# A change to a kernel

A Trainium2 kernel in Tile for eight cores. Each change is traced through the code before it is run; then its result is given, and at the end why.

## The inputs

From the reference program:

~~~python
kernel_name = 'mk_cond_resid_d1_seqx_r2_45fdf4'
_drawn_inputs = setup_float32
def setup_float32(seed: int=0):
    np.random.seed(seed)
    _w = jnp.asarray
    def _rec_inputs():
        import jax
        import jax.numpy as jnp
        _rk = jax.random.key(0)
        x = -0.000125 + 0.9999 * jax.random.normal(jax.random.fold_in(_rk, 1), (32, 512, 512), jnp.float32)
        _lenS = 512 - jax.random.randint(jax.random.fold_in(_rk, 7), (32,), 0, max(1, 512 // 4) + 1, jnp.int32)
        _lenS2 = 512 - jax.random.randint(jax.random.fold_in(_rk, 8), (32,), 0, max(1, 512 // 4) + 1, jnp.int32)
        cond_1024 = -0.00493535 + 1.00056 * jax.random.normal(jax.random.fold_in(_rk, 11), (32, 512), jnp.float32)
        return (x, cond_1024)
    x, cond_1024 = _rec_inputs()
    def _L0_cond_setup():
        import jax, jax.numpy as jnp
        import numpy as np
        import math
        N, T, D, H = (64, 256, 512, 512)
        key = jax.random.key(0)
        k1, k2, k3, k4 = jax.random.split(key, 4)
        x = jax.random.normal(k1, (N, T, D), dtype=jnp.float32)
        h0 = jax.random.normal(k2, (N, H), dtype=jnp.float32)
        Wx = jax.random.normal(k3, (D, 4 * H), dtype=jnp.float32) / math.sqrt(D)
        Wh = jax.random.normal(k4, (H, 4 * H), dtype=jnp.float32) / math.sqrt(H)
        b = jnp.zeros((4 * H,), dtype=jnp.float32)
        return {'x': x, 'h0': h0, 'Wx': Wx, 'Wh': Wh, 'b': b}
    _L0_cond_all = _L0_cond_setup()
    _L0_cond_in = {k: v for k, v in _L0_cond_all.items() if k in ('Wx', 'Wh', 'b')}
    del _L0_cond_all
    return {'x': x, 'cond_1024': cond_1024, 'L0_cond_Wx': _L0_cond_in['Wx'], 'L0_cond_Wh': _L0_cond_in['Wh'], 'L0_cond_b': _L0_cond_in['b']}
def setup_float32(seed=0):
    import zlib
    import numpy as np
    out = dict(_drawn_inputs(seed))
    spreads = {'L0_cond_b': (0.0, 0.1)}
    factors = {}
    for name, (base, spread) in spreads.items():
        noise = np.random.default_rng([zlib.crc32(name.encode()), seed]).standard_normal(out[name].shape)
        drawn = base * np.exp(spread * noise) if base else spread * noise
        out[name] = jnp.asarray(drawn.astype(out[name].dtype))
    for name, factor in factors.items():
        out[name] = (out[name] * factor).astype(out[name].dtype)
    return out
def setup_inputs():
    return {k: jnp.asarray(v).astype(jnp.bfloat16) for k, v in setup_float32(0).items()}
~~~

## The kernel

This version passes the check below.

~~~python
from contextlib import ExitStack
import concourse.bass as bass
from concourse import mybir
from concourse.masks import make_identity
BF = mybir.dt.bfloat16
F32 = mybir.dt.float32
AF = mybir.ActivationFunctionType
OP = mybir.AluOpType
ET = mybir.EngineType
GROUPS = [[0], [1, 2], [3]]
CHUNK_GROUP = {j: g for g, js in enumerate(GROUPS) for j in js}
GATE = [2, 0, 1, 3]
SB = 16
XB = 32
def input_shard_spec():
    b = ("core_a", "core_b", "hbm")
    return {"x": (b, None, None), "cond_1024": (b, None)}
def plan(T, queues):
    P, ODUE, GAP = 26.7, 400, 200
    arrive = {(0, k): 0.0 for k in range(4)}
    free = {"PE": 0.0, "ACT": 0.0, "DVE": 0.0}
    left, pend, wait, done, log = {}, [], [], {}, []
    hold_bank, reads = {}, {}
    low = {"ACT": [], "DVE": []}
    queues = [list(q) for q in queues]
    def add(t):
        for j in range(4):
            g = CHUNK_GROUP[j]
            for k in range(4):
                for s in range(4):
                    key = ("o" if s == 0 else "a", t, g)
                    left[key] = left.get(key, 0) + 1
                    pend.append((t * 1e5 + g * GAP + (ODUE if s == 0 else 0), k, t, j, s, key))
        pend.sort()
    add(0)
    steps = 1
    def put(q):
        _, _, dur, task = q.pop(0)
        log.append((free["PE"], ("fill", task)))
        if task[0] == "tr":
            e, h = ("ACT", 158) if task[1] == "x" else ("DVE", 203)
            low[e].append((free["PE"] + dur + 205, h, ("low",) + task[1:]))
        free["PE"] += dur
    def room(q):
        return q and q[0][0] < steps and (q[0][3][0] != "tr" or len(low["ACT"]) + len(low["DVE"]) < 2)
    while True:
        best = None
        for x in pend:
            a = arrive.get((x[2], x[1]))
            if a is None or reads.get(x[5][2], 0):
                continue
            m = max(free["PE"], a, hold_bank.get(x[5][2], 0))
            if best is None or m < best[1] - 1e-9:
                best = ("PE", m, x)
        cand = [best] if best else []
        for e in ("ACT", "DVE"):
            ws = [w for w in wait if w[0] == e]
            m = 1e30
            if ws:
                m = min(max(free[e], w[1]) for w in ws)
                cand.append((e, m, min((w for w in ws if max(free[e], w[1]) <= m + 1e-9), key=lambda w: w[2])))
            if low[e]:
                r, h, task = low[e][0]
                if max(free[e], r) + h <= m:
                    cand.append((e, max(free[e], r), (e, r, h, task)))
        if not cand:
            break
        e, m, x = min(cand, key=lambda c: c[1])
        if e == "PE":
            for q in queues:
                while room(q) and m - free["PE"] >= 0.6 * q[0][2]:
                    put(q)
            m = max(m, free["PE"])
            pend.remove(x)
            free["PE"] = m + P
            _, k, t, j, s, key = x
            log.append((m, ("mm", t, j, s, k)))
            left[key] -= 1
            if left[key] == 0:
                reads[key[2]] = reads.get(key[2], 0) + 1
                wait.append(("ACT", m + 200, t * 1e5 + (0 if key[0] == "a" else 300), ("sig",) + key))
            if steps < T and t == steps - 1 and k == 3:
                add(steps)
                steps += 1
                for q in queues:
                    while room(q) and q[0][1] < steps:
                        put(q)
        elif x[3][0] == "low":
            low[e].pop(0)
            log.append((m, x[3]))
            free[e] = m + x[2]
        else:
            wait.remove(x)
            kind, z, t, g = x[3]
            js = GROUPS[g]
            n = 4 * len(js)
            log.append((m, x[3]))
            if kind == "sig":
                reads[g] -= 1
                h = 51 + (3 * n if z == "a" else n) / 1.2
                hold_bank[g] = m + h + 174
                if z == "a":
                    wait.append(("DVE", m + h + 152, t * 1e5 + 1, ("op1", z, t, g)))
                else:
                    done["o", t, g] = m + h + 152
            elif kind == "op1":
                h = 69 + 2 * n / 0.96
                wait.append(("DVE", m + h + 127, t * 1e5 + 0.5, ("op2", z, t, g)))
            elif kind == "op2":
                h = 69 + n / 0.96
                wait.append(("ACT", m + h + 128, t * 1e5, ("tanh", z, t, g)))
            elif kind == "tanh":
                h = 93 + n / 1.2
                done["t", t, g] = m + h + 142
            else:
                h = 69 + n / 0.96
                for j in js:
                    arrive[t + 1, j] = m + h + 149
            free[e] = m + h
            if kind in ("sig", "tanh") and ("o", t, g) in done and ("t", t, g) in done:
                wait.append(("DVE", max(done.pop(("o", t, g)), done.pop(("t", t, g))), t * 1e5, ("h", z, t, g)))
    rest = [("fill", f[3]) for q in queues for f in q]
    return [y for _, _, y in sorted((a, i, y) for i, (a, y) in enumerate(log))], rest
def kernel(tc, ins, outs):
    nc = tc.nc
    x, cond, Wx, Wh, bvec = (ins[k] for k in ("x", "cond_1024", "L0_cond_Wx", "L0_cond_Wh", "L0_cond_b"))
    out = outs[0]
    B, T, D = x.shape
    NX = T // XB
    with ExitStack() as es:
        cp = es.enter_context(tc.tile_pool(name="const", bufs=1))
        wp = es.enter_context(tc.tile_pool(name="work", bufs=3))
        op = es.enter_context(tc.tile_pool(name="outp", bufs=3))
        gp = es.enter_context(tc.tile_pool(name="gates", bufs=2, space=bass.MemoryType.PSUM))
        tp = es.enter_context(tc.tile_pool(name="tps", bufs=2, space=bass.MemoryType.PSUM))
        wx = cp.tile([128, 4, 2048], BF, name="wx")
        wh = cp.tile([128, 4, 2048], BF, name="wh")
        xn = cp.tile([128, NX, 512], BF, name="xn")
        xT = [cp.tile([128, 4, XB, 4], BF, name=f"xT{i}") for i in range(NX)]
        h0 = cp.tile([128, 4, 4], BF, name="h0")
        hist = [cp.tile([128, 4, XB, 4], BF, name=f"hist{i}") for i in range(NX)]
        ident = cp.tile([128, 128], BF, name="ident")
        biasT = cp.tile([128, 128], BF, name="biasT")
        c0 = cp.tile([4, 512], BF, name="c0")
        def load_x(i):
            nc.sync.dma_start(out=xn[:, i], in_=x[:, i * XB:(i + 1) * XB, :].rearrange("b t d -> t b d"))
        load_x(0)
        for k in range(4):
            nc.sync.dma_start(out=wx[:, k], in_=Wx[k * 128:(k + 1) * 128, :])
        nc.scalar.dma_start(out=c0[:], in_=cond[:, :])
        nc.gpsimd.memset(biasT[:], 0.0)
        for s in range(4):
            nc.scalar.dma_start(out=biasT[s * 4:(s + 1) * 4, :], in_=bvec[GATE[s] * 512:(GATE[s] + 1) * 512].rearrange("(j m) -> j m", m=128))
        for k in range(4):
            nc.scalar.dma_start(out=wh[:, k], in_=Wh[k * 128:(k + 1) * 128, :])
        for i in range(1, NX):
            load_x(i)
        make_identity(nc, ident[:])
        inds = []
        for gi, js in enumerate(GROUPS):
            nj = len(js)
            ind = cp.tile([128, SB, 4, nj, 4], BF, name=f"ind{gi}")
            for a, j in enumerate(js):
                src = ident[:, j:j + 13:4].unsqueeze(1).unsqueeze(3).to_broadcast([128, SB, 4, 4])
                nc.vector.tensor_copy(out=ind[:, :, :, a, :], in_=src)
            nc.vector.tensor_scalar_mul(ind[:, :, 3], ind[:, :, 3], 2.0)
            inds.append(ind)
        for k in range(4):
            nc.vector.tensor_scalar_mul(wx[:, k, 1536:2048], wx[:, k, 1536:2048], 2.0)
        for k in range(4):
            nc.vector.tensor_scalar_mul(wh[:, k, 1536:2048], wh[:, k, 1536:2048], 2.0)
        for k in range(4):
            pt = tp.tile([128, 128], BF, name="pt")
            nc.tensor.transpose(pt[:, 0:4], c0[:, k * 128:(k + 1) * 128], ident[:4, :4])
            nc.vector.tensor_copy(out=h0[:, k, :], in_=pt[:, 0:4])
        pts = {}
        def transpose(z, i, k):
            pts[z, i, k] = tp.tile([128, 128], BF, name="pt")
            src = xn[:, i, k * 128:(k + 1) * 128] if z == "x" else hist[i][:, k].rearrange("p t b -> p (t b)")
            nc.tensor.transpose(pts[z, i, k][:], src, ident[:])
        ys = {}
        def finish(z, i, k):
            pt = pts.pop((z, i, k))
            if z == "x":
                nc.scalar.copy(xT[i][:, k], pt[:].rearrange("p (t b) -> p t b", b=4))
                return
            if k == 0:
                ys[i] = op.tile([128, 512], BF, name="y")
            y = ys[i]
            nc.vector.tensor_tensor(out=y[:, k * 128:(k + 1) * 128], in0=pt[:], in1=xn[:, i, k * 128:(k + 1) * 128], op=OP.add)
            if k == 3:
                every = op.tile([128, 8, 512], BF, name="every")
                with tc.collective(replica_groups=[list(range(8))], shared_outs=[every[:]], sems=1) as cc:
                    (recv,) = cc.sems
                    cc.remote_dma_broadcast_einops(every[:], y[:], remote_sem=recv, repeat="R p f -> S p R f")
                    cc.wait_inc(recv, 16, acquire=[every[:]])
                for r in range(8):
                    q = nc.scalar if i == NX - 1 and r % 2 else nc.sync
                    q.dma_start(out=out[r * B:(r + 1) * B, i * XB:(i + 1) * XB, :].rearrange("b t d -> t b d"), in_=every[:, r])
        for k in range(4):
            transpose("x", 0, k)
            finish("x", 0, k)
        S, TH, UV = {}, {}, {}
        for gi, js in enumerate(GROUPS):
            n = 4 * len(js)
            s = wp.tile([128, 5 * n], F32, name=f"S{gi}")
            nc.vector.memset(s[:, 4 * n:5 * n], 0.5)
            S[0, gi] = s
        blocks = {}
        def psum(bk, gi):
            if (bk, gi) not in blocks:
                blocks[bk, gi] = gp.tile([128, SB, 4, len(GROUPS[gi]), 4], F32, name=f"ps{gi}")
            return blocks[bk, gi]
        def fill_list(bk):
            r = []
            for gi, js in enumerate(GROUPS):
                w = 4 // len(js)
                r += [("bias", bk, gi, t) for t in range(0, SB, w)]
                r += [("x", bk, gi, s, a, k) for s in range(4) for a in range(len(js)) for k in range(4)]
            return r
        def fill(f):
            bk, gi = f[1], f[2]
            ps = psum(bk, gi)
            js = GROUPS[gi]
            if f[0] == "bias":
                t, w = f[3], 4 // len(js)
                nc.tensor.matmul(ps[:, t:t + w], biasT[:], inds[gi][:, t:t + w], start=(t == 0), stop=False, skip_group_check=True)
            else:
                s, a, k = f[3:]
                col = GATE[s] * 512 + js[a] * 128
                nc.tensor.matmul(ps[:, :, s, a, :], wx[:, k, col:col + 128], xT[bk * SB // XB][:, k, bk * SB % XB:bk * SB % XB + SB, :],
                                 start=False, stop=False, skip_group_check=True)
        def mm(t, j, s, k):
            gi = CHUNK_GROUP[j]
            a = GROUPS[gi].index(j)
            col = GATE[s] * 512 + j * 128
            nc.tensor.matmul(psum(t // SB, gi)[:, t % SB, s, a, :], wh[:, k, col:col + 128], hist[(t - 1) // XB][:, k, (t - 1) % XB] if t else h0[:, k],
                             start=False, stop=(k == 3), skip_group_check=True)
        def step(kind, z, t, gi):
            js = GROUPS[gi]
            nj = len(js)
            n = 4 * nj
            s = S[t, gi]
            if kind == "sig":
                ps = psum(t // SB, gi)
                if z == "a":
                    nc.scalar.activation(s[:, n:4 * n], ps[:, t % SB, 1:4], AF.Sigmoid)
                else:
                    nc.scalar.activation(s[:, 0:n], ps[:, t % SB, 0], AF.Sigmoid)
            elif kind == "op1":
                UV[gi] = wp.tile([128, 2 * n], F32, name=f"uv{gi}")
                nc.vector.scalar_tensor_tensor(UV[gi][:], s[:, 3 * n:5 * n], 0.5, s[:, n:3 * n], OP.subtract, OP.mult)
            elif kind == "op2":
                S[t + 1, gi] = wp.tile([128, 5 * n], F32, name=f"S{gi}")
                nc.vector.scalar_tensor_tensor(S[t + 1, gi][:, 4 * n:5 * n], UV[gi][:, 0:n], 0.5, UV[gi][:, n:2 * n], OP.add, OP.add)
            elif kind == "tanh":
                TH[gi] = wp.tile([128, n], F32, name=f"th{gi}")
                nc.scalar.activation(TH[gi][:], S[t + 1, gi][:, 4 * n:5 * n], AF.Tanh, bias=-1.0, scale=2.0)
            else:
                nc.vector.tensor_tensor(out=hist[t // XB][:, js[0]:js[0] + nj, t % XB], in0=s[:, 0:n], in1=TH[gi][:], op=OP.mult)
        NB = T // SB
        fills = []
        for bk in range(1, NB):
            fl = fill_list(bk)
            for i, f in enumerate(fl):
                fills.append(((bk - 1) * SB + 1, (bk - 1) * SB + 2 + (i * (SB - 3)) // len(fl), 53.4, f))
        trs = [((i - 2) * XB + 6 * k, (i - 2) * XB + 6 * k + 6, 107, ("tr", "x", i, k)) for i in range(1, NX) for k in range(4)]
        trs += [((i + 1) * XB + 3 + 6 * k, (i + 1) * XB + 9 + 6 * k, 107, ("tr", "y", i, k)) for i in range(NX) for k in range(4)]
        trs.sort()
        with tc.manual_schedule(engines={ET.PE, ET.Activation, ET.DVE}):
            for f in fill_list(0):
                fill(f)
            order, rest = plan(T, [fills, trs])
            for task in order:
                if task[0] == "fill":
                    (transpose if task[1][0] == "tr" else fill)(*(task[1][1:] if task[1][0] == "tr" else task[1:]))
                elif task[0] == "mm":
                    mm(*task[1:])
                elif task[0] == "low":
                    finish(*task[1:])
                else:
                    step(*task)
            for _, f in rest:
                transpose(*f[1:])
                finish(*f[1:])
~~~

## The check

Each version is built for the chip and then run in the instruction-level simulator with its race detector on. The run must end, and the outputs must be finite and agree with the reference within bounds. A version can fail by a data race, a semaphore race, a deadlock, NaN or inf, wrong values, a read of memory that it has not written, or a refusal by the build. The simulator fills memory that was never written with NaN and refuses most reads of bytes that still belong to an earlier tile. Tile gives a tile its slot at its first write; tiles of one tag take their slots in the order in which the code first writes them, while other ready work may be reordered; a deadlock over slots is found when the kernel is built.

## Change 1, to the kernel above

~~~diff
--- before.py
+++ after.py
@@ -7,119 +7,161 @@
 AF = mybir.ActivationFunctionType
 OP = mybir.AluOpType
 ET = mybir.EngineType
-GROUPS = [[0], [1, 2], [3]]
-CHUNK_GROUP = {j: g for g, js in enumerate(GROUPS) for j in js}
 GATE = [2, 0, 1, 3]
-SB = 16
+CB = 32
+WIN = CB // 4
 XB = 32
+ORDER = [
+    (0.5140, -1), (0.6030, 10), (0.6038, 6), (0.6847, 26), (0.6915, 14), (0.7910, 9), (0.8450, 15), (0.9115, 5),
+    (0.9322, 11), (0.9747, 7), (0.9749, 8), (0.9758, 4), (0.9773, 13), (0.9891, 16), (0.9915, 12), (1.0018, 3),
+    (1.0366, 0), (1.1933, 25), (1.1956, 27), (1.2505, 24), (1.2992, 1), (1.3007, 2), (1.3008, 22), (1.3010, 21),
+    (1.3091, 23), (1.3173, 20), (1.4497, 30), (1.4587, 28), (1.4597, 29), (1.4604, -1), (1.4711, 31), (1.5068, -1),
+    (1.5703, -1), (1.5712, 19), (1.5934, 17), (1.6000, 18), (1.6000, -1),
+]
 def input_shard_spec():
     b = ("core_a", "core_b", "hbm")
     return {"x": (b, None, None), "cond_1024": (b, None)}
-def plan(T, queues):
-    P, ODUE, GAP = 26.7, 400, 200
+def block_of(t, j):
+    e = WIN * (j + 1)
+    return (0, 0) if t < e else (1 + (t - e) // CB, e + (t - e) // CB * CB)
+def plan(T, fills, trs):
+    P, N, L = 26.7, 4, 1e30
+    seq = []
+    for t in range(T):
+        for pos, e in ORDER:
+            if t == 0 and e >= 0 and e % 4 < 3:
+                pos = -1 + 0.1 * (e % 4) + 0.01 * (e // 16) + 0.001 * (e // 4 % 4)
+            seq.append((t + pos, t, e))
+    seq.sort()
     arrive = {(0, k): 0.0 for k in range(4)}
-    free = {"PE": 0.0, "ACT": 0.0, "DVE": 0.0}
-    left, pend, wait, done, log = {}, [], [], {}, []
-    hold_bank, reads = {}, {}
+    c_at = {(0, g): 0.0 for g in range(4)}
+    left, sig_end, o_at, th_at, a_at = {}, {}, {}, {}, {}
+    pe = act = dve = 0.0
+    wait = {"ACT": [], "DVE": []}
     low = {"ACT": [], "DVE": []}
-    queues = [list(q) for q in queues]
-    def add(t):
-        for j in range(4):
-            g = CHUNK_GROUP[j]
-            for k in range(4):
-                for s in range(4):
-                    key = ("o" if s == 0 else "a", t, g)
-                    left[key] = left.get(key, 0) + 1
-                    pend.append((t * 1e5 + g * GAP + (ODUE if s == 0 else 0), k, t, j, s, key))
-        pend.sort()
-    add(0)
-    steps = 1
-    def put(q):
-        _, _, dur, task = q.pop(0)
-        log.append((free["PE"], ("fill", task)))
+    log = []
+    fills, trs = list(fills), list(trs)
+    ip = 0
+    def bank_ready(t, o, g):
+        m = 0.0
+        for tt, oo in ((t, 1 - o), (t - 1, 0), (t - 1, 1)):
+            if tt >= 0 and left.get((tt, oo, g), 1) == 0:
+                e = sig_end.get((tt, oo, g))
+                if e is None:
+                    return None
+                m = max(m, e)
+        return m
+    def put(task):
+        nonlocal pe
+        log.append((pe, ("fill", task)))
+        d = 53.4
         if task[0] == "tr":
-            e, h = ("ACT", 158) if task[1] == "x" else ("DVE", 203)
-            low[e].append((free["PE"] + dur + 205, h, ("low",) + task[1:]))
-        free["PE"] += dur
-    def room(q):
-        return q and q[0][0] < steps and (q[0][3][0] != "tr" or len(low["ACT"]) + len(low["DVE"]) < 2)
+            d = 107
+            q, h = ("ACT", 158) if task[1] == "x" else ("DVE", 203)
+            low[q].append((pe + d + 205, h, ("low",) + task[1:]))
+        pe += d
+    def fill_ok(f, now):
+        if f[0] > tcur:
+            return False
+        e = f[0] - 1
+        return e < 0 or all(sig_end.get((e, o, (f[2][2] - 1) % 4), L) <= now + 30 for o in (0, 1))
+    tcur = 0
     while True:
-        best = None
-        for x in pend:
-            a = arrive.get((x[2], x[1]))
-            if a is None or reads.get(x[5][2], 0):
-                continue
-            m = max(free["PE"], a, hold_bank.get(x[5][2], 0))
-            if best is None or m < best[1] - 1e-9:
-                best = ("PE", m, x)
-        cand = [best] if best else []
-        for e in ("ACT", "DVE"):
-            ws = [w for w in wait if w[0] == e]
-            m = 1e30
-            if ws:
-                m = min(max(free[e], w[1]) for w in ws)
-                cand.append((e, m, min((w for w in ws if max(free[e], w[1]) <= m + 1e-9), key=lambda w: w[2])))
-            if low[e]:
-                r, h, task = low[e][0]
-                if max(free[e], r) + h <= m:
-                    cand.append((e, max(free[e], r), (e, r, h, task)))
+        cand = []
+        if ip < len(seq):
+            _, t, e = seq[ip]
+            if e < 0:
+                cand.append((pe, 0, "PE", None))
+            else:
+                a = arrive.get((t, e % 4))
+                if a is not None:
+                    r = bank_ready(t, e // 16, e // 4 % 4)
+                    if r is not None:
+                        cand.append((max(pe, a, r), 0, "PE", None))
+        for q, free in (("ACT", act), ("DVE", dve)):
+            m = L
+            if wait[q]:
+                w = min(wait[q], key=lambda w: (max(free, w[0]), w[0]))
+                m = max(free, w[0])
+                cand.append((m, 1, q, w))
+            if low[q]:
+                r, h, task = low[q][0]
+                if max(free, r) + h <= m:
+                    cand.append((max(free, r), 2, q, low[q][0]))
         if not cand:
             break
-        e, m, x = min(cand, key=lambda c: c[1])
-        if e == "PE":
-            for q in queues:
-                while room(q) and m - free["PE"] >= 0.6 * q[0][2]:
-                    put(q)
-            m = max(m, free["PE"])
-            pend.remove(x)
-            free["PE"] = m + P
-            _, k, t, j, s, key = x
-            log.append((m, ("mm", t, j, s, k)))
-            left[key] -= 1
-            if left[key] == 0:
-                reads[key[2]] = reads.get(key[2], 0) + 1
-                wait.append(("ACT", m + 200, t * 1e5 + (0 if key[0] == "a" else 300), ("sig",) + key))
-            if steps < T and t == steps - 1 and k == 3:
-                add(steps)
-                steps += 1
-                for q in queues:
-                    while room(q) and q[0][1] < steps:
-                        put(q)
-        elif x[3][0] == "low":
-            low[e].pop(0)
-            log.append((m, x[3]))
-            free[e] = m + x[2]
+        m, cls, q, x = min(cand, key=lambda c: c[:2])
+        if q == "PE":
+            _, t, e = seq[ip]
+            ip += 1
+            tcur = max(tcur, t)
+            if e < 0:
+                pe = m
+                npend = len(low["ACT"]) + len(low["DVE"])
+                if trs and trs[0][0] <= t and npend == 0:
+                    put(trs.pop(0)[2])
+                elif fills and fill_ok(fills[0], m):
+                    put(fills.pop(0)[2])
+                last = ip >= len(seq) or all(y[2] >= 0 or y[1] > t for y in seq[ip:ip + 40])
+                while last and fills and fills[0][1] <= t and fill_ok(fills[0], 1e29):
+                    put(fills.pop(0)[2])
+                continue
+            o, g = e // 16, e // 4 % 4
+            n = 1 if o else 3
+            for s in ((0,) if o else (1, 2, 3)):
+                log.append((m, ("mm", t, g, s, e % 4)))
+            pe = m + n * P
+            left[t, o, g] = left.get((t, o, g), 4) - 1
+            if left[t, o, g] == 0:
+                wait["ACT"].append((m + (n - 1) * P + 200, ("sig", o, t, g)))
+            continue
+        if cls == 2:
+            low[q].pop(0)
+            log.append((m, x[2]))
+            if q == "ACT":
+                act = m + x[1]
+            else:
+                dve = m + x[1]
+            continue
+        wait[q].remove(x)
+        log.append((m, x[1]))
+        kind, o, t, g = x[1]
+        if kind == "sig":
+            h = 51 + (1 if o else 3) * N / 1.2
+            sig_end[t, o, g] = m + h + 174
+            if o:
+                o_at[t, g] = m + h + 152
+            else:
+                a_at[t, g] = m + h + 152
+                if (t, g) in c_at:
+                    wait["DVE"].append((max(a_at[t, g], c_at[t, g]), ("op1", 0, t, g)))
+        elif kind == "op1":
+            h = 69 + 2 * N / 0.96
+            wait["DVE"].append((m + h + 127, ("op2", 0, t, g)))
+        elif kind == "op2":
+            h = 69 + N / 0.96
+            wait["ACT"].append((m + h + 135, ("tanh", 0, t, g)))
+        elif kind == "tanh":
+            h = 51 + N / 1.2
+            th_at[t, g] = m + h + 137
+        elif kind == "dup":
+            h = 51 + N / 1.2
+            c_at[t + 1, g] = m + h + 152
+            if (t + 1, g) in a_at:
+                wait["DVE"].append((max(a_at[t + 1, g], c_at[t + 1, g]), ("op1", 0, t + 1, g)))
         else:
-            wait.remove(x)
-            kind, z, t, g = x[3]
-            js = GROUPS[g]
-            n = 4 * len(js)
-            log.append((m, x[3]))
-            if kind == "sig":
-                reads[g] -= 1
-                h = 51 + (3 * n if z == "a" else n) / 1.2
-                hold_bank[g] = m + h + 174
-                if z == "a":
-                    wait.append(("DVE", m + h + 152, t * 1e5 + 1, ("op1", z, t, g)))
-                else:
-                    done["o", t, g] = m + h + 152
-            elif kind == "op1":
-                h = 69 + 2 * n / 0.96
-                wait.append(("DVE", m + h + 127, t * 1e5 + 0.5, ("op2", z, t, g)))
-            elif kind == "op2":
-                h = 69 + n / 0.96
-                wait.append(("ACT", m + h + 128, t * 1e5, ("tanh", z, t, g)))
-            elif kind == "tanh":
-                h = 93 + n / 1.2
-                done["t", t, g] = m + h + 142
-            else:
-                h = 69 + n / 0.96
-                for j in js:
-                    arrive[t + 1, j] = m + h + 149
-            free[e] = m + h
-            if kind in ("sig", "tanh") and ("o", t, g) in done and ("t", t, g) in done:
-                wait.append(("DVE", max(done.pop(("o", t, g)), done.pop(("t", t, g))), t * 1e5, ("h", z, t, g)))
-    rest = [("fill", f[3]) for q in queues for f in q]
+            h = 69 + N / 0.96
+            arrive[t + 1, g] = m + h + 149
+            if t + 1 < T:
+                wait["ACT"].append((m + h + 129, ("dup", 0, t, g)))
+        if q == "ACT":
+            act = m + h
+        else:
+            dve = m + h
+        if kind in ("sig", "tanh") and (t, g) in o_at and (t, g) in th_at:
+            wait["DVE"].append((max(o_at.pop((t, g)), th_at.pop((t, g))), ("h", 0, t, g)))
+    assert ip == len(seq) and not fills
+    rest = [y[2] for y in trs]
     return [y for _, _, y in sorted((a, i, y) for i, (a, y) in enumerate(log))], rest
 def kernel(tc, ins, outs):
     nc = tc.nc
@@ -127,150 +169,163 @@
     out = outs[0]
     B, T, D = x.shape
     NX = T // XB
+    oblocks = [(i * XB, XB) for i in range(NX - 1)]
+    for n in (16, 8, 4, 4):
+        oblocks.append((oblocks[-1][0] + oblocks[-1][1], n) if oblocks else (0, n))
     with ExitStack() as es:
         cp = es.enter_context(tc.tile_pool(name="const", bufs=1))
         wp = es.enter_context(tc.tile_pool(name="work", bufs=3))
         op = es.enter_context(tc.tile_pool(name="outp", bufs=3))
-        gp = es.enter_context(tc.tile_pool(name="gates", bufs=2, space=bass.MemoryType.PSUM))
-        tp = es.enter_context(tc.tile_pool(name="tps", bufs=2, space=bass.MemoryType.PSUM))
+        gp = es.enter_context(tc.tile_pool(name="gates", bufs=5, space=bass.MemoryType.PSUM))
+        qp = es.enter_context(tc.tile_pool(name="cells", bufs=1, space=bass.MemoryType.PSUM))
+        tp = es.enter_context(tc.tile_pool(name="tps", bufs=1, space=bass.MemoryType.PSUM))
         wx = cp.tile([128, 4, 2048], BF, name="wx")
         wh = cp.tile([128, 4, 2048], BF, name="wh")
         xn = cp.tile([128, NX, 512], BF, name="xn")
-        xT = [cp.tile([128, 4, XB, 4], BF, name=f"xT{i}") for i in range(NX)]
+        xo = cp.tile([64, 4, 512], BF, name="xo")
+        xT = cp.tile([128, 4, T * 4], BF, name="xT")
         h0 = cp.tile([128, 4, 4], BF, name="h0")
         hist = [cp.tile([128, 4, XB, 4], BF, name=f"hist{i}") for i in range(NX)]
         ident = cp.tile([128, 128], BF, name="ident")
         biasT = cp.tile([128, 128], BF, name="biasT")
         c0 = cp.tile([4, 512], BF, name="c0")
+        cells = [qp.tile([128, 2, 2, 4], F32, name=f"cells{i}") for i in range(2)]
         def load_x(i):
             nc.sync.dma_start(out=xn[:, i], in_=x[:, i * XB:(i + 1) * XB, :].rearrange("b t d -> t b d"))
         load_x(0)
-        for k in range(4):
-            nc.sync.dma_start(out=wx[:, k], in_=Wx[k * 128:(k + 1) * 128, :])
+        nc.gpsimd.memset(biasT[:], 0.0)
         nc.scalar.dma_start(out=c0[:], in_=cond[:, :])
-        nc.gpsimd.memset(biasT[:], 0.0)
         for s in range(4):
             nc.scalar.dma_start(out=biasT[s * 4:(s + 1) * 4, :], in_=bvec[GATE[s] * 512:(GATE[s] + 1) * 512].rearrange("(j m) -> j m", m=128))
         for k in range(4):
-            nc.scalar.dma_start(out=wh[:, k], in_=Wh[k * 128:(k + 1) * 128, :])
+            nc.sync.dma_start(out=wx[:, k], in_=Wx[k * 128:(k + 1) * 128, :])
+        for k in range(4):
+            nc.sync.dma_start(out=wh[:, k], in_=Wh[k * 128:(k + 1) * 128, :])
         for i in range(1, NX):
             load_x(i)
+        for i, (t0, n) in enumerate(oblocks[NX - 1:]):
+            nc.sync.dma_start(out=xo[:4 * n, i], in_=x[:, t0:t0 + n, :].rearrange("b t d -> t b d"))
         make_identity(nc, ident[:])
-        inds = []
-        for gi, js in enumerate(GROUPS):
-            nj = len(js)
-            ind = cp.tile([128, SB, 4, nj, 4], BF, name=f"ind{gi}")
-            for a, j in enumerate(js):
-                src = ident[:, j:j + 13:4].unsqueeze(1).unsqueeze(3).to_broadcast([128, SB, 4, 4])
-                nc.vector.tensor_copy(out=ind[:, :, :, a, :], in_=src)
-            nc.vector.tensor_scalar_mul(ind[:, :, 3], ind[:, :, 3], 2.0)
-            inds.append(ind)
-        for k in range(4):
-            nc.vector.tensor_scalar_mul(wx[:, k, 1536:2048], wx[:, k, 1536:2048], 2.0)
-        for k in range(4):
-            nc.vector.tensor_scalar_mul(wh[:, k, 1536:2048], wh[:, k, 1536:2048], 2.0)
-        for k in range(4):
-            pt = tp.tile([128, 128], BF, name="pt")
-            nc.tensor.transpose(pt[:, 0:4], c0[:, k * 128:(k + 1) * 128], ident[:4, :4])
-            nc.vector.tensor_copy(out=h0[:, k, :], in_=pt[:, 0:4])
+        ind = cp.tile([128, 4, 4, 4, 4], BF, name="ind")
+        for j in range(4):
+            nc.vector.tensor_copy(out=ind[:, j], in_=ident[:, j:j + 13:4].unsqueeze(1).unsqueeze(3).to_broadcast([128, 4, 4, 4]))
+        for j in range(4):
+            nc.vector.tensor_scalar_mul(ind[:, j, :, 3], ind[:, j, :, 3], 2.0)
         pts = {}
         def transpose(z, i, k):
-            pts[z, i, k] = tp.tile([128, 128], BF, name="pt")
-            src = xn[:, i, k * 128:(k + 1) * 128] if z == "x" else hist[i][:, k].rearrange("p t b -> p (t b)")
-            nc.tensor.transpose(pts[z, i, k][:], src, ident[:])
+            pt = pts[z, i, k] = tp.tile([128, 128], BF, name="pt")
+            if z == "x":
+                nc.tensor.transpose(pt[:], xn[:, i, k * 128:(k + 1) * 128], ident[:])
+            else:
+                t0, n = oblocks[i]
+                nc.tensor.transpose(pt[:4 * n], hist[t0 // XB][:, k, t0 % XB:t0 % XB + n].rearrange("p t b -> p (t b)"), ident[:])
         ys = {}
         def finish(z, i, k):
             pt = pts.pop((z, i, k))
             if z == "x":
-                nc.scalar.copy(xT[i][:, k], pt[:].rearrange("p (t b) -> p t b", b=4))
+                nc.scalar.copy(xT[:, k, i * XB * 4:(i + 1) * XB * 4], pt[:])
                 return
+            t0, n = oblocks[i]
             if k == 0:
-                ys[i] = op.tile([128, 512], BF, name="y")
+                ys[i] = op.tile([4 * n, 512], BF, name=f"y{n}")
             y = ys[i]
-            nc.vector.tensor_tensor(out=y[:, k * 128:(k + 1) * 128], in0=pt[:], in1=xn[:, i, k * 128:(k + 1) * 128], op=OP.add)
-            if k == 3:
-                every = op.tile([128, 8, 512], BF, name="every")
-                with tc.collective(replica_groups=[list(range(8))], shared_outs=[every[:]], sems=1) as cc:
-                    (recv,) = cc.sems
-                    cc.remote_dma_broadcast_einops(every[:], y[:], remote_sem=recv, repeat="R p f -> S p R f")
-                    cc.wait_inc(recv, 16, acquire=[every[:]])
+            xs = xn[:, i] if n == XB else xo[:4 * n, i - NX + 1]
+            nc.vector.tensor_tensor(out=y[:, k * 128:(k + 1) * 128], in0=pt[:4 * n], in1=xs[:, k * 128:(k + 1) * 128], op=OP.add)
+            if k < 3:
+                return
+            every = op.tile([4 * n, 8, 512], BF, name=f"every{n}")
+            with tc.collective(replica_groups=[list(range(8))], shared_outs=[every[:]], sems=1) as cc:
+                (recv,) = cc.sems
+                cc.remote_dma_broadcast_einops(every[:], y[:], remote_sem=recv, repeat="R p f -> S p R f")
+                cc.wait_inc(recv, 16, acquire=[every[:]])
+            late = t0 + n == T
+            if n < 8:
+                for t in range(n):
+                    q = nc.scalar if late and t % 2 else nc.sync
+                    q.dma_start(out=out[:, t0 + t, :].rearrange("(r b) d -> b r d", b=B), in_=every[t * B:(t + 1) * B])
+            else:
                 for r in range(8):
-                    q = nc.scalar if i == NX - 1 and r % 2 else nc.sync
-                    q.dma_start(out=out[r * B:(r + 1) * B, i * XB:(i + 1) * XB, :].rearrange("b t d -> t b d"), in_=every[:, r])
+                    q = nc.sync
+                    q.dma_start(out=out[r * B:(r + 1) * B, t0:t0 + n, :].rearrange("b t d -> t b d"), in_=every[:, r])
+        for k in range(4):
+            pt = tp.tile([128, 128], BF, name="pt")
+            nc.tensor.transpose(pt[:, 0:4], c0[:, k * 128:(k + 1) * 128], ident[:4, :4])
+            nc.vector.tensor_copy(out=h0[:, k, :], in_=pt[:, 0:4])
         for k in range(4):
             transpose("x", 0, k)
             finish("x", 0, k)
-        S, TH, UV = {}, {}, {}
-        for gi, js in enumerate(GROUPS):
-            n = 4 * len(js)
-            s = wp.tile([128, 5 * n], F32, name=f"S{gi}")
-            nc.vector.memset(s[:, 4 * n:5 * n], 0.5)
-            S[0, gi] = s
+        S, UV = {}, {}
+        for g in range(4):
+            S[0, g] = wp.tile([128, 20], F32, name=f"S{g}")
+            nc.vector.memset(S[0, g][:, 16:20], 0.5)
+        for k in range(4):
+            nc.vector.tensor_scalar_mul(wx[:, k, 1536:2048], wx[:, k, 1536:2048], 2.0)
+        for k in range(4):
+            nc.vector.tensor_scalar_mul(wh[:, k, 1536:2048], wh[:, k, 1536:2048], 2.0)
         blocks = {}
-        def psum(bk, gi):
-            if (bk, gi) not in blocks:
-                blocks[bk, gi] = gp.tile([128, SB, 4, len(GROUPS[gi]), 4], F32, name=f"ps{gi}")
-            return blocks[bk, gi]
-        def fill_list(bk):
-            r = []
-            for gi, js in enumerate(GROUPS):
-                w = 4 // len(js)
-                r += [("bias", bk, gi, t) for t in range(0, SB, w)]
-                r += [("x", bk, gi, s, a, k) for s in range(4) for a in range(len(js)) for k in range(4)]
+        def psum(b, j):
+            if (b, j) not in blocks:
+                blocks[b, j] = gp.tile([128, CB, 4, 4], F32, name="ps")
+            return blocks[b, j]
+        def span(b, j):
+            t0 = 0 if b == 0 else WIN * (j + 1) + CB * (b - 1)
+            return t0, min(T, WIN * (j + 1) + CB * b)
+        def pieces(b, j):
+            t0, t1 = span(b, j)
+            r = [("bias", b, j, t, min(t + 4, t1)) for t in range(t0, t1, 4)]
+            r += [("x", b, j, t, min(t + 16, t1), k, s) for t in range(t0, t1, 16) for k in range(4) for s in range(4)]
             return r
         def fill(f):
-            bk, gi = f[1], f[2]
-            ps = psum(bk, gi)
-            js = GROUPS[gi]
-            if f[0] == "bias":
-                t, w = f[3], 4 // len(js)
-                nc.tensor.matmul(ps[:, t:t + w], biasT[:], inds[gi][:, t:t + w], start=(t == 0), stop=False, skip_group_check=True)
-            else:
-                s, a, k = f[3:]
-                col = GATE[s] * 512 + js[a] * 128
-                nc.tensor.matmul(ps[:, :, s, a, :], wx[:, k, col:col + 128], xT[bk * SB // XB][:, k, bk * SB % XB:bk * SB % XB + SB, :],
+            kind, b, j, t, t1 = f[:5]
+            t0 = span(b, j)[0]
+            ps = psum(b, j)[:, t - t0:t1 - t0]
+            if kind == "bias":
+                nc.tensor.matmul(ps, biasT[:], ind[:, j, :t1 - t], start=(t == t0), stop=False, skip_group_check=True)
+            else:
+                k, s = f[5:]
+                col = GATE[s] * 512 + j * 128
+                nc.tensor.matmul(ps[:, :, s], wx[:, k, col:col + 128], xT[:, k, t * 4:t1 * 4].rearrange("p (t b) -> p t b", b=4),
                                  start=False, stop=False, skip_group_check=True)
         def mm(t, j, s, k):
-            gi = CHUNK_GROUP[j]
-            a = GROUPS[gi].index(j)
+            b, t0 = block_of(t, j)
             col = GATE[s] * 512 + j * 128
-            nc.tensor.matmul(psum(t // SB, gi)[:, t % SB, s, a, :], wh[:, k, col:col + 128], hist[(t - 1) // XB][:, k, (t - 1) % XB] if t else h0[:, k],
+            nc.tensor.matmul(psum(b, j)[:, t - t0, s, :], wh[:, k, col:col + 128], hist[(t - 1) // XB][:, k, (t - 1) % XB] if t else h0[:, k],
                              start=False, stop=(k == 3), skip_group_check=True)
-        def step(kind, z, t, gi):
-            js = GROUPS[gi]
-            nj = len(js)
-            n = 4 * nj
-            s = S[t, gi]
+        def step(kind, o, t, g):
+            cell, th = cells[g % 2][:, g // 2, 0], cells[g % 2][:, g // 2, 1]
+            s = S[t, g]
             if kind == "sig":
-                ps = psum(t // SB, gi)
-                if z == "a":
-                    nc.scalar.activation(s[:, n:4 * n], ps[:, t % SB, 1:4], AF.Sigmoid)
+                b, t0 = block_of(t, g)
+                ps = psum(b, g)[:, t - t0]
+                if o:
+                    nc.scalar.activation(s[:, 0:4], ps[:, 0], AF.Sigmoid)
                 else:
-                    nc.scalar.activation(s[:, 0:n], ps[:, t % SB, 0], AF.Sigmoid)
+                    nc.scalar.activation(s[:, 4:16], ps[:, 1:4], AF.Sigmoid)
+                    S[t + 1, g] = wp.tile([128, 20], F32, name=f"S{g}")
             elif kind == "op1":
-                UV[gi] = wp.tile([128, 2 * n], F32, name=f"uv{gi}")
-                nc.vector.scalar_tensor_tensor(UV[gi][:], s[:, 3 * n:5 * n], 0.5, s[:, n:3 * n], OP.subtract, OP.mult)
+                UV[g] = wp.tile([128, 8], F32, name=f"uv{g}")
+                nc.vector.scalar_tensor_tensor(UV[g][:], s[:, 12:20], 0.5, s[:, 4:12], OP.subtract, OP.mult)
             elif kind == "op2":
-                S[t + 1, gi] = wp.tile([128, 5 * n], F32, name=f"S{gi}")
-                nc.vector.scalar_tensor_tensor(S[t + 1, gi][:, 4 * n:5 * n], UV[gi][:, 0:n], 0.5, UV[gi][:, n:2 * n], OP.add, OP.add)
+                nc.vector.scalar_tensor_tensor(cell, UV[g][:, 0:4], 0.5, UV[g][:, 4:8], OP.add, OP.add)
             elif kind == "tanh":
-                TH[gi] = wp.tile([128, n], F32, name=f"th{gi}")
-                nc.scalar.activation(TH[gi][:], S[t + 1, gi][:, 4 * n:5 * n], AF.Tanh, bias=-1.0, scale=2.0)
-            else:
-                nc.vector.tensor_tensor(out=hist[t // XB][:, js[0]:js[0] + nj, t % XB], in0=s[:, 0:n], in1=TH[gi][:], op=OP.mult)
-        NB = T // SB
+                nc.scalar.activation(th, cell, AF.Tanh, bias=-1.0, scale=2.0)
+            elif kind == "dup":
+                nc.scalar.copy(S[t + 1, g][:, 16:20], cell)
+            else:
+                nc.vector.tensor_tensor(out=hist[t // XB][:, g, t % XB], in0=s[:, 0:4], in1=th, op=OP.mult)
         fills = []
-        for bk in range(1, NB):
-            fl = fill_list(bk)
-            for i, f in enumerate(fl):
-                fills.append(((bk - 1) * SB + 1, (bk - 1) * SB + 2 + (i * (SB - 3)) // len(fl), 53.4, f))
-        trs = [((i - 2) * XB + 6 * k, (i - 2) * XB + 6 * k + 6, 107, ("tr", "x", i, k)) for i in range(1, NX) for k in range(4)]
-        trs += [((i + 1) * XB + 3 + 6 * k, (i + 1) * XB + 9 + 6 * k, 107, ("tr", "y", i, k)) for i in range(NX) for k in range(4)]
+        for w in range(T // WIN - 1):
+            b, j = block_of((w + 1) * WIN, w % 4)[0], w % 4
+            fl = pieces(b, j)
+            fills += [(w * WIN, w * WIN + int((i + 1) * 7.7 / len(fl)), f) for i, f in enumerate(fl)]
+        trs = [(32 * i - 46 + 3 * k if i > 1 else 0, 0, ("tr", "x", i, k)) for i in range(1, NX) for k in range(4)]
+        trs += [(t0 + n + 1 + (3 * k if n == XB else 0), 0, ("tr", "y", i, k)) for i, (t0, n) in enumerate(oblocks) for k in range(4)]
         trs.sort()
         with tc.manual_schedule(engines={ET.PE, ET.Activation, ET.DVE}):
-            for f in fill_list(0):
+            init = [pieces(0, j) for j in range(4)]
+            for f in sorted((f for fl in init for f in fl), key=lambda f: (f[0], f[5] if f[0] == "x" else 0)):
                 fill(f)
-            order, rest = plan(T, [fills, trs])
+            order, rest = plan(T, fills, trs)
             for task in order:
                 if task[0] == "fill":
                     (transpose if task[1][0] == "tr" else fill)(*(task[1][1:] if task[1][0] == "tr" else task[1:]))
@@ -280,6 +335,6 @@
                     finish(*task[1:])
                 else:
                     step(*task)
-            for _, f in rest:
+            for f in rest:
                 transpose(*f[1:])
                 finish(*f[1:])
~~~

### Trace

1. The diff, hunk by hunk.
- Header: `GROUPS` and `SB` go; `CB = 32`, `WIN = 8` and a fixed `ORDER` of 32 matmul entries plus five idle slots come in.
- `plan`: rewritten around `seq`, `fill_ok`, `bank_ready` and a new `dup` stage.
- Pools: `gates` bufs 5 with one tag `ps`, new `cells` PSUM pool with two tiles, `tps` bufs 1. `xT` becomes one tile; `xo` is new.
- Output: `oblocks` cuts the last 32 steps into 16, 8, 4, 4; tags `y{n}`, `every{n}`; new DMAs for n < 8.
- Gate blocks: `span`, `pieces`, `fill`, `mm` per chunk, staggered by 8 steps.
- `step`: cell and tanh move into PSUM; `dup` copies the cell to SBUF.

2. PSUM space. `ps` is [128,32,4,4] F32 = 512·4 = 2048 bytes, one bank; five slots take 5 banks. `cells0` and `cells1` take 2, `pt` takes 1. The total is exactly 8 of 8.

3. SBUF per partition, in KiB. `wx`, `wh`, `xn`, `xT` and the sixteen `hist` tiles are 16 each = 80; `xo` 4; `c0`, `ident`, `biasT`, `ind`, `h0` about 2. `every32/16/8/4` are 8·3 each = 96; `y` tags 1·3·4 = 12. The work tiles add about 1.5. The sum is near 196, against the roughly 208 the Trainium skill's SBUF page gives. It fits.

4. Does `ORDER` ever wait on itself? Entry e is o = e//16, g = e//4%4, k = e%4, and all 0..31 occur once. Step t+1 entries with k = 2 start at 1.6030; group 2 (8..11, 24..27) is finished by 1.2505. For k = 1 the first is 1.7910; group 1 ends at 1.3173. For k = 3 it is 1.8450; group 3 ends at 1.4711. For k = 0 it is 1.9749; group 0 ends at 1.6000 (18). Every `arrive` can therefore be set, and for t = 0 the k < 3 entries only move earlier. `bank_ready` returns None only while a completed set's `sig` still sits in `wait`. `assert ip == len(seq)` holds.

5. Are all fills of a block placed before its first matmul? Window w fills block ((w+1)*8, w%4), with latest deadline `w*WIN + int(7.7)` = 8w+7. The last slot of step 8w+7 is at 8w+8.6000, and the first matmul of step 8w+8 is at 8w+8.6030. At that slot `last` is true, because later -1 entries belong to a later t. The `while` drains them as `fill_ok(...,1e29)` needs only that step 8w-1's two sigs were planned, which later matmuls already required. For w = 62: block_of(504,2) gives b = 16, span 504..512, 18 pieces. Chunks 0, 1, 3 end with starts 488, 496, 480, so coverage is complete.

6. Slots of `ps`. First writes are (0,0),(0,1),(0,2),(0,3), since bias keys sort before x and the sort is stable; then w = 0 takes slot five. w = 1 needs (0,0), whose last step is 7; `fill_ok` asks `sig_end` for (7, o, (1-1)%4 = 0). The sig's log time is below the fill's, so the release precedes the write in program order. Middle, w = 33: j = 1, t from 272, its predecessor group 0 ended at 263 = 33·8-1. No cycle over slots appears.

7. Written bits. Only the bias piece with `t == t0` has start=True, and it is first in `pieces`; it clears the bank, other bias pieces overwrite, x pieces and matmuls add. In `ORDER` k = 3 is not always last of its group (group 2: k 2,1,3,0), so `stop=True` comes before another accumulation. The Trainium skill's PSUM page says `last_mm` behaves as flag 0, and `skip_group_check=True` is set. Sums stay right.

8. Is `xT` written before the fills read it? w = 0, span 8..40, reads i = 1 from piece 24 on; forced deadline int(25·0.1925) = 4, and five slots a step give at most about that rate earlier. The four `tr x 1` have threshold 0 and take any slot with `npend == 0`. ACT work is about 0.9 µs a step, and a step's chain is longer, so a 158 ns gap for the copy each step or so is plausible but not proved from the lines. Slack is about four steps for k = 0 and seven for k = 3. For i = 2: thresholds 18..27, first need near 36; comfortable. The earlier y transposes sort outside this interval.

9. `pt` with one slot: `npend == 0` means the former `finish` is already in the log at an earlier time. The `rest` loop alternates transpose and finish. The preamble does likewise.

10. Cells. op2 (VectorE) writes fp32 to PSUM, tanh (ScalarE) reads and writes PSUM, `h` has one PSUM input (`th`) and one SBUF input, `dup` reads PSUM into SBUF. These are permitted. Could op2 of t+1 overwrite before `dup` or tanh reads? op1 of t+1 waits for `c_at`, set by `dup`, which follows `h`, which follows tanh. ScalarE and VectorE do meet in one bank (g and g+2), which the PSUM page calls a collision; both live in one tile, so Tile's bank tracking orders them.

11. `S`. op1 reads columns 12:20: 12:16 from sig, 16:20 from `dup` or the memset at t = 0. `S[t+1,g]` is made at sig a of t, before `dup`. Three slots suffice, as `h` of t is the last read. `S[512,g]` is never written, so it takes no slot. The algebra of op1, op2, tanh is unchanged.

12. Output blocks. `oblocks` is fifteen of 32, then (480,16),(496,8),(504,4),(508,4); `i - NX + 1` runs 0..3, within `xo`. The order is t*4+b in the rows of `xo` and `pt` and in the columns of `hist`. The y transpose threshold t0+n+1: by 0.514 of that step, matmuls of step t0+n with every k (31 at 1.4711, for example) have run, so `hist` is complete. For n = 4, `every[t*B:(t+1)*B]` is [4,8,512], matching "b r d". The ACT-queue stores belong to i = 18, which has threshold 513 and falls in `rest`, so no ACT work waits behind them.

13. Does the broadcast still give 16 increments with 64, 32 or 16 partitions? The builder's splitting is not printed; DMA completion counts on the DMA page are 16 whatever the shape. Nothing printed contradicts `wait_inc(recv, 16)`.

14. Weighing: no certain fault was found. The riskiest new access is the w = 0 fill reading `xT` for t 32..39, closed by threshold 0 with `trs` served before fills. Next are the shared `cells` banks, closed by tile-level bank ordering, and the small broadcasts. The forecast is a pass.

Verdict before the run: it passes the check (chance of passing: 80 in 100).

### Result

The version passed the check.

## Why change 1 passed

A near version deadlocked:

~~~text
concourse.bass_interp.DeadlockException: Deadlock detected!
Tile ps_1190 (needed by I-1191, InstMatmult from kernel.py::283) is waiting for a slot of tag 'ps' (without tag= or offset=, a tile's tag is its name) of pool 'gates' (bufs=5); all of that tag's slots are held by ps_228, ps_231, ps_236, ps_243, ps_434.
If the tiles on a line above must be live at the same time, raise bufs= for their tag or give some of them another tag.
Core 0, ins I-1194, InstMatmult from kernel.py::283 deadlocked waiting for instruction I-1191, InstMatmult from kernel.py::283 to start in instruction I-1194
[cut]
~~~

From that version to this one:

~~~diff
--- before.py
+++ after.py
@@ -104,5 +104,5 @@
                     put(fills.pop(0)[2])
                 last = ip >= len(seq) or all(y[2] >= 0 or y[1] > t for y in seq[ip:ip + 40])
-                while last and fills and fills[0][1] <= t + 1 and fill_ok(fills[0], L):
+                while last and fills and fills[0][1] <= t and fill_ok(fills[0], 1e29):
                     put(fills.pop(0)[2])
                 continue
@@ -320,5 +320,5 @@
             fills += [(w * WIN, w * WIN + int((i + 1) * 7.7 / len(fl)), f) for i, f in enumerate(fl)]
         trs = [(32 * i - 46 + 3 * k if i > 1 else 0, 0, ("tr", "x", i, k)) for i in range(1, NX) for k in range(4)]
-        trs += [(t0 + n + (3 * k if n == XB else 0), 0, ("tr", "y", i, k)) for i, (t0, n) in enumerate(oblocks) for k in range(4)]
+        trs += [(t0 + n + 1 + (3 * k if n == XB else 0), 0, ("tr", "y", i, k)) for i, (t0, n) in enumerate(oblocks) for k in range(4)]
         trs.sort()
         with tc.manual_schedule(engines={ET.PE, ET.Activation, ET.DVE}):
~~~

The near version broke at the first reuse of a slot of tag `ps`: window 0's block takes the fifth and last free slot. Window 1's block reuses the slot of block (0,0), whose last step is 7, and PE runs in the planned order. So a window-1 fill must come after every step-7 matmul of group 0. The last idle slot of step 7 and entry 18, an `o` matmul of group 0, share position 1.6000, and the sort puts the -1 slot first. By then step 8's slot at 8.5140 has already raised `tcur` to 8.

The near version's `fills[0][1] <= t + 1` let window 1's first fill (deadline 8) in there. Its `fill_ok(fills[0], L)` let it through: an unplanned sigmoid defaults to `L`, and `L <= L + 30` holds. The fill then waits for a sigmoid that needs entry 18, queued behind it on PE. The message agrees: five `ps` tiles held, a sixth wanted, likely the four initial blocks, window 0's, and window 1's.

Here `<= t` delays that forced fill, and 1e29 makes a missing sigmoid fail the test. The idle-slot path uses the real time `m`, which a missing sigmoid also fails. From the code, either of these two edits alone would stop this cycle (not run). The third edit, the threshold of the y transposes, plays no part in it: in the near version the first of them is due at step 32.

On a chip. No chip run of this version is shown, and a pass in the simulator leaves that open.

The trace in hindsight. Steps 5 and 6 decided it: they tie each forced fill to planned sigmoids of step 8w-1 and put the release before the fill. They did not test the case that breaks, the tie of entry 18 with the last idle slot, and step 14 ranked the `xT` read as riskier. Step 8 left the `xT` copy "plausible but not proved"; the pass settles it for this plan in the simulator. Step 13 guessed at the broadcast count from the DMA completion rule; the settled reason is eight senders adding 2 each, 16 in all.

To carry over. When a planner emits an in-order PE queue and a new tile reuses a slot, check that a forced placement cannot precede the matmuls leading to the old tile's last read, including equal sort keys and a "not planned" default compared with itself.
